# A change to a kernel

A Trainium2 kernel in Tile for eight cores. Each change is traced through the code before it is run; then its result is given, and at the end why.

## The inputs

From the reference program:

~~~python
kernel_name = 'mk_metaformer_d1_conv_nhwc256_r2_977fab'
~~~

The reference program's inputs, by name, type and shape, before any split over the cores:

~~~text
x: bfloat16 [4, 32, 32, 128]
L0_conv_w_offset: bfloat16 [3, 3, 128, 27]
L0_conv_b_offset: bfloat16 [27]
L0_conv_filt: bfloat16 [128, 128, 3, 3]
L0_ffn_gate_w: bfloat16 [128, 8]
L0_ffn_gate_b: bfloat16 [8]
L0_ffn_W1: bfloat16 [8, 128, 256]
L0_ffn_b1: bfloat16 [8, 256]
L0_ffn_W2: bfloat16 [8, 256, 128]
L0_ffn_b2: bfloat16 [8, 128]
~~~

## The kernel

This version passes the check below.

~~~python
import numpy as np
import concourse.bass as bass
from concourse import mybir
F32 = mybir.dt.float32
BF16 = mybir.dt.bfloat16
F16 = mybir.dt.float16
ALU = mybir.AluOpType
ACT = mybir.ActivationFunctionType
CORES = 8
TILES = 4
CHUNKS = 6
E = 8
def input_shard_spec():
    return {"x": (("core_a", "core_b"), None, None, None)}
def kernel(tc, ins, outs):
    nc = tc.nc
    out = outs[0]
    x = ins["x"].rearrange("b h w c -> (b h w) c")
    p = np.arange(128)
    a, w = p // 32, p % 32
    base = np.zeros((128, 27), np.float32)
    base[:, 0:9] = (a + 2)[:, None]
    base[:, 9:18] = w[:, None] + (np.arange(9) % 3)[None, :] - 1
    tie = np.tile(-1e-6 * np.arange(8, dtype=np.float32), (128, 1))
    const_np = np.concatenate(
        [
            np.eye(128, dtype=np.float32),
            base,
            np.tile(np.arange(32, dtype=np.float32), (128, 1)),
            tie,
            a[:, None],
            a[:, None] + 4,
            np.ones((128, 1)),
        ],
        axis=1,
    ).astype(np.float32)
    const_dram = nc.inline_tensor(np.ascontiguousarray(const_np), name="const_tab")
    flags_np = np.full((2, CHUNKS + 1), 1e-6, np.float32)
    flags_np[1, CHUNKS] = 16
    flags_np[0, CHUNKS] = 0
    flags_np[0, 0] = 3e38
    flags_np[1, CHUNKS - 1] = 3e38
    flags_dram = nc.inline_tensor(flags_np, name="flag_tab")
    zeros_dram = nc.inline_tensor(np.zeros((1, 1024), np.float32), name="zero_tab")
    with (
        tc.sbuf_pool(name="cst", bufs=1) as cst,
        tc.sbuf_pool(name="wk", bufs=2) as wk,
        tc.sbuf_pool(name="big", bufs=1) as big,
        tc.psum_pool(name="pA", bufs=1) as pA,
        tc.psum_pool(name="pB", bufs=4) as pB,
        tc.psum_pool(name="pO", bufs=1) as pO,
        tc.psum_pool(name="pC", bufs=2) as pC,
    ):
        nc.scalar.preload_act_table(ACT.Gelu)
        pid = nc.sync.partition_id()
        half = pid % 2
        xl = big.tile([128, CHUNKS, 128], BF16, name="xl")
        flags = cst.tile([128, CHUNKS + 1], F32, name="flags")
        cf = cst.tile([128, 198], F32, name="cf")
        woff = cst.tile([128, 9, 27], BF16, name="woff")
        boff = cst.tile([128, 27], BF16, name="boff")
        filt = cst.tile([128, 1152], BF16, name="filt")
        gw = cst.tile([128, 8], BF16, name="gw")
        gbb = cst.tile([128, 8], BF16, name="gbb")
        gwb = cst.tile([128, 8], BF16, name="gwb")
        w1b = cst.tile([128, 8, 256], BF16, name="w1b")
        b2p = cst.tile([128, 128], BF16, name="b2p")
        w1 = cst.tile([128, 8, 256], BF16, name="w1")
        w2 = cst.tile([128, 8, 2, 128], BF16, name="w2")
        warm = cst.tile([128, 512], BF16, name="warm")
        nc.vector.memset(warm[:], 0.5)
        for i in range(16):
            pw = pB.tile([128, 512], F32, name="pw", tag="B")
            nc.tensor.matmul(pw[:], lhsT=warm[:, 0:128], rhs=warm[:], start=True, stop=True)
        nc.scalar.dma_start(out=cf[:], in_=const_dram[:, :])
        nc.sync.dma_start(
            out=xl[:, 1:5, :], in_=x[bass.ds(half * 512, 512), :].rearrange("(j p) c -> p j c", p=128)
        )
        nc.sync.dma_start(
            out=xl[:, 0:6:5, :],
            in_=x[bass.ds(half * 384, 640), :].rearrange("(g p) c -> p g c", p=128)[:, 0:5:4, :],
        )
        nc.sync.dma_start(out=flags[:], in_=flags_dram[bass.ds(half, 1), :].broadcast_to([128, CHUNKS + 1]))
        nc.scalar.dma_start(out=woff[:], in_=ins["L0_conv_w_offset"].rearrange("i j c o -> c (i j) o"))
        nc.scalar.dma_start(
            out=boff[:], in_=ins["L0_conv_b_offset"].rearrange("(a o) -> a o", a=1).broadcast_to([128, 27])
        )
        nc.sync.dma_start(out=filt[:], in_=ins["L0_conv_filt"].rearrange("f c i j -> f (c i j)"))
        nc.sync.dma_start(out=w1[1:128], in_=ins["L0_ffn_W1"][:, 1:128, :].rearrange("e d h -> d e h"))
        nc.sync.dma_start(
            out=w1b[1:128],
            in_=ins["L0_ffn_W1"][:, 0:1, :].rearrange("e a h -> a e h").broadcast_to([127, 8, 256]),
        )
        nc.sync.dma_start(out=w1[0:1], in_=ins["L0_ffn_b1"].rearrange("(a e) h -> a e h", a=1))
        nc.sync.dma_start(
            out=w1b[0:1].rearrange("a e h -> a (e h)"), in_=zeros_dram[:, :].bitcast(BF16)
        )
        nc.sync.dma_start(out=gw[:], in_=ins["L0_ffn_gate_w"][:, :])
        nc.sync.dma_start(out=gwb[:], in_=ins["L0_ffn_gate_w"][0:1, :].broadcast_to([128, 8]))
        nc.sync.dma_start(
            out=gbb[:], in_=ins["L0_ffn_gate_b"].rearrange("(a o) -> a o", a=1).broadcast_to([128, 8])
        )
        nc.gpsimd.memset(b2p[:], 0.0)
        nc.sync.dma_start(out=b2p[0:8, :], in_=ins["L0_ffn_b2"][:, :])
        nc.sync.dma_start(out=w2[:], in_=ins["L0_ffn_W2"].rearrange("e (k h) d -> h e k d", k=2))
        ident = cst.tile([128, 128], F16, name="ident")
        identb = cst.tile([128, 128], BF16, name="identb")
        basec = cst.tile([128, 27], F32, name="basec")
        mhalf = cst.tile([128, 8], F32, name="mhalf")
        iota = cf[:, 155:187]
        lo_y, hi_y, ones = cf[:, 195:196], cf[:, 196:197], cf[:, 197:198]
        xT = [big.tile([128, CHUNKS, 4, 32], F16, name=f"xT{i}") for i in range(3)]
        xTr = [v[:].rearrange("c j r w -> c (j r) w") for v in xT]
        Z = [[big.tile([128, 3, 128], F16, name=f"Z{ki}_{j}") for j in range(5)] for ki in range(3)]
        filtT = cst.tile([128, 9, 128], F16, name="filtT")
        offA = big.tile([128, TILES, 27], F32, name="offA")
        off = [offA[:, t] for t in range(TILES)]
        mkA = big.tile([128, TILES, 9], F32, name="mkA")
        okA = big.tile([128, TILES, 9], F32, name="okA")
        tres = [big.tile([128, 2, 128], F32, name=f"tres{q}") for q in range(2)]
        res = big.tile([128, TILES, 128], F32, name="res")
        xn2T = [big.tile([128, 2, 128], F16, name=f"xn2T{q}") for q in range(2)]
        xn2s = [big.tile([128, 128], F16, name=f"xn2_{t}") for t in range(TILES)]
        cwp = [big.tile([128, 2, 128], F16, name=f"cwp{q}") for q in range(2)]
        cws = [big.tile([128, 2, 8], F32, name=f"cw{q}") for q in range(2)]
        w1c = cst.tile([128, 8, 256], F16, name="w1c")
        gwc = cst.tile([128, 8], F16, name="gwc")
        gbt = cst.tile([128, 8], F32, name="gbt")
        nc.gpsimd.memset(mhalf[:], -0.5)
        nc.gpsimd.memset(xTr[0][:, :, 0:1], 0.0)
        nc.gpsimd.memset(xTr[2][:, :, 31:32], 0.0)
        nc.gpsimd.tensor_copy(identb[:], cf[:, 0:128])
        GROUPS = [slice(1, 3), slice(3, 5), slice(0, 6, 5)]
        mv = [big.tile([128, 2, 2], F32, name=f"mv{g}") for g in range(3)]
        rs = [big.tile([128, 2], F32, name=f"rs{g}") for g in range(3)]
        nm = [big.tile([128, 2], F32, name=f"nm{g}") for g in range(3)]
        xn = [big.tile([128, 2, 128], F16, name=f"xn{g}") for g in range(3)]
        pxs, sts = [None] * 3, [None] * 3
        def ln_stats(g):
            xg = xl[:, GROUPS[g], :]
            st = wk.tile([128, 2, 6], F32, name="st")
            for i in range(2):
                nc.vector.bn_stats(st[:, i, :], xg[:, i, :])
            sts[g] = st
        def ln_rstd(g):
            for i in range(2):
                nc.vector.bn_aggr(mv[g][:, i, :], sts[g][:, i, :])
            if g < 2:
                nc.vector.tensor_scalar_add(rs[g][:], mv[g][:, :, 1], 1e-6)
            else:
                nc.vector.tensor_tensor(rs[g][:], mv[g][:, :, 1], flags[:, 0:6:5], ALU.add)
            nc.gpsimd.tensor_tensor(rs[g][:], rs[g][:], mhalf[:, 0:2], ALU.pow)
        def ln_norm(g, eng):
            xg = xl[:, GROUPS[g], :]
            nc.vector.scalar_tensor_tensor(nm[g][:], mv[g][:, :, 0], -1.0, rs[g][:], ALU.mult, ALU.mult)
            px = pB.tile([128, 2, 4, 32], F16, name="px", tag="B")
            for i in range(2):
                sc, bi = rs[g][:, i : i + 1], nm[g][:, i : i + 1]
                if eng is nc.scalar and i == 1:
                    nc.scalar.activation(xn[g][:, i, :], xg[:, i, :], ACT.Identity, bias=bi, scale=sc)
                else:
                    nc.vector.tensor_scalar(xn[g][:, i, :], xg[:, i, :], sc, bi, ALU.mult, ALU.add)
            for i in range(2):
                nc.tensor.transpose(px[:, i].rearrange("c r w -> c (r w)"), xn[g][:, i, :], ident[:])
            pxs[g] = px
        def ln_copy(g, copy):
            px, sl = pxs[g], GROUPS[g]
            copy(xT[0][:, sl, :, 1:32], px[:, :, :, 0:31])
            copy(xT[1][:, sl], px[:])
            copy(xT[2][:, sl, :, 0:31], px[:, :, :, 1:32])
        def filt_transposes():
            fv = filt[:].rearrange("f (c k) -> f k c", k=9)
            for g in range(3):
                pt = pB.tile([128, 3, 128], BF16, name="pt", tag="B")
                for k in range(3):
                    nc.tensor.transpose(pt[:, k, :], fv[:, 3 * g + k, :], identb[:])
                nc.scalar.copy(filtT[:, 3 * g : 3 * g + 3, :], pt[:])
        def make_off(t):
            po = pC.tile([128, 27], F32, name="po", tag="C")
            for k in range(9):
                ki, kj = divmod(k, 3)
                r = 4 * t + 3 + ki
                nc.tensor.matmul(
                    po[:],
                    lhsT=xTr[kj][:, r : r + 4, :].rearrange("c r w -> c (r w)"),
                    rhs=woff[:, k, :],
                    start=(k == 0),
                    stop=(k == 8),
                )
            nc.vector.tensor_add(off[t], po[:], basec[:])
            nc.scalar.activation(mkA[:, t], off[t][:, 18:27], ACT.Tanh, scale=0.5)
        def near_mask(t):
            nc.vector.tensor_scalar(okA[:, t], off[t][:, 0:9], lo_y, None, ALU.is_ge)
            nc.vector.scalar_tensor_tensor(okA[:, t], off[t][:, 0:9], hi_y, okA[:, t], ALU.is_le, ALU.mult)
        def make_z(j, ki):
            pz = pB.tile([128, 3, 128], F32, name="pz", tag="B")
            r = 4 * j + 1 + ki
            nc.tensor.matmul(
                pz[:],
                lhsT=xTr[1][:, r : r + 4, :].rearrange("c r w -> c (r w)"),
                rhs=filtT[:, 3 * ki : 3 * ki + 3, :],
                start=True,
                stop=True,
            )
            nc.scalar.copy(Z[ki][j][:], pz[:])
        SEQ = [1, 0, 2, 3]
        SLOT = {t: i % 2 for i, t in enumerate(SEQ)}
        dds = [big.tile([128, 9, 40], F32, name=f"dd{i}") for i in range(2)]
        mks = [big.tile([128, 9], F32, name=f"mk{i}") for i in range(2)]
        hhs = [big.tile([128, 9, 40], F16, name=f"hh{i}") for i in range(2)]
        hys = [big.tile([128, 9, 8, 2], F16, name=f"hy{i}") for i in range(2)]
        def hat_dist(t, eng, ks=slice(0, 9)):
            dd, n = dds[SLOT[t]][:, ks], ks.stop - ks.start
            eng.tensor_tensor(
                dd[:, :, 0:32],
                off[t][:, 9:18][:, ks].unsqueeze(2).to_broadcast([128, n, 32]),
                iota.unsqueeze(1).to_broadcast([128, n, 32]),
                ALU.subtract,
            )
            eng.tensor_tensor(
                dd[:, :, 32:40],
                off[t][:, 0:9][:, ks].unsqueeze(2).to_broadcast([128, n, 8]),
                iota[:, 0:8].unsqueeze(1).to_broadcast([128, n, 8]),
                ALU.subtract,
            )
            nc.scalar.activation(dd, dd, ACT.Abs)
        def hat_mask(t):
            nc.gpsimd.tensor_scalar(mkA[:, t], mkA[:, t], 0.5, 0.5, ALU.mult, ALU.add)
            nc.gpsimd.tensor_tensor(mks[SLOT[t]][:], mkA[:, t], okA[:, t], ALU.mult)
        def hat_weights(t, ks=slice(0, 9)):
            hh, hy, n = hhs[SLOT[t]][:, ks], hys[SLOT[t]][:, ks], ks.stop - ks.start
            nc.vector.tensor_scalar(hh, dds[SLOT[t]][:, ks], 1.0, -1.0, ALU.min, ALU.add)
            nc.vector.tensor_tensor(
                hy,
                hh[:, :, 32:40].unsqueeze(3).to_broadcast([128, n, 8, 2]),
                mks[SLOT[t]][:, ks].unsqueeze(2).unsqueeze(3).to_broadcast([128, n, 8, 2]),
                ALU.mult,
            )
        STEPS = [(t, ki) for t in SEQ for ki in range(3)]
        STs, pss, Ss, pcs = {}, {}, {}, {}
        def products(t, ki):
            hh, hy = hhs[SLOT[t]], hys[SLOT[t]]
            ST = wk.tile([128, 3, 8, 16, 2], F16, name="ST", bufs=4)
            for kj in (2, 0, 1):
                k = 3 * ki + kj
                eng = nc.gpsimd if kj == 2 and ki < 2 and (t, ki) != STEPS[0] else nc.vector
                eng.tensor_tensor(
                    ST[:, kj],
                    hy[:, k].unsqueeze(2).to_broadcast([128, 8, 16, 2]),
                    hh[:, k, 0:32].rearrange("p (a b) -> p a b", b=2).unsqueeze(1).to_broadcast([128, 8, 16, 2]),
                    ALU.mult,
                )
            STs[t, ki] = ST
        def transposes(t, ki):
            ps = pB.tile([128, 3, 2, 128], F16, name="ps", tag="B")
            for kj in range(3):
                for ch in range(2):
                    nc.tensor.transpose(
                        ps[:, kj, ch, :],
                        STs[t, ki][:, kj, 4 * ch : 4 * ch + 4].rearrange("p a b c -> p (a b c)"),
                        ident[:],
                    )
            s = wk.tile([128, 3, 2, 128], F16, name="S", bufs=4)
            if ki < 2:
                nc.scalar.copy(s[:], ps[:])
            else:
                nc.vector.tensor_copy(s[:], ps[:])
            Ss[t, ki] = s
        def gather(t, ki):
            if ki == 0:
                pcs[t] = pO.tile([128, 128], F32, name="pc", tag="O")
            for kj in range(3):
                for ch in range(2):
                    nc.tensor.matmul(
                        pcs[t][:],
                        lhsT=Ss[t, ki][:, kj, ch, :],
                        rhs=Z[ki][t + ch][:, kj, :],
                        start=(ki == 0 and kj == 0 and ch == 0),
                        stop=(ki == 2 and kj == 2 and ch == 1),
                    )
        ln2 = {}
        def residual(t):
            q, i = divmod(t, 2)
            nc.vector.tensor_add(tres[q][:, i, :], pcs[t][:], res[:, t, :])
        def ln2_stats(t):
            q, i = divmod(t, 2)
            tr = tres[q][:, i, :]
            st2 = wk.tile([128, 6], F32, name="st2")
            mv2 = wk.tile([128, 2], F32, name="mv2")
            nc.vector.bn_stats(st2[:], tr)
            nc.vector.bn_aggr(mv2[:], st2[:])
            rs2 = wk.tile([128, 1], F32, name="rs2")
            nc.vector.tensor_scalar_add(rs2[:], mv2[:, 1:2], 1e-5)
            nc.gpsimd.tensor_tensor(rs2[:], rs2[:], mhalf[:, 0:1], ALU.pow)
            ln2[t] = (mv2, rs2)
        def ln2_norm(t):
            q, i = divmod(t, 2)
            mv2, rs2 = ln2[t]
            nm2 = wk.tile([128, 1], F32, name="nm2")
            nc.vector.scalar_tensor_tensor(nm2[:], mv2[:, 0:1], -1.0, rs2[:], ALU.mult, ALU.mult)
            nc.vector.tensor_scalar(
                xn2s[t][:, 1:128], tres[q][:, i, 1:128], rs2[:], nm2[:], ALU.mult, ALU.add
            )
        def ln2_transpose(t):
            q, i = divmod(t, 2)
            pt2 = pA.tile([128, 128], F16, name="pt2", tag="A")
            nc.tensor.transpose(pt2[:], xn2s[t][:], ident[:])
            nc.scalar.copy(xn2T[q][:, i, :], pt2[:])
        lgs = [big.tile([128, 2, 8], F32, name=f"lg{q}") for q in range(2)]
        m8s = [big.tile([128, 2, 8], F32, name=f"m8{q}") for q in range(2)]
        ths = [big.tile([128, 2, 8], F32, name=f"th{q}") for q in range(2)]
        def gate_a(q):
            pg = pA.tile([128, 2, 8], F32, name="pg", tag="A")
            for i in range(2):
                nc.tensor.matmul(pg[:, i, :], lhsT=xn2T[q][:, i, :], rhs=gwc[:], start=True, stop=True)
            lg, m8, th = lgs[q], m8s[q], ths[q]
            nc.vector.tensor_tensor(lg[:], pg[:], gbt[:].unsqueeze(1).to_broadcast([128, 2, 8]), ALU.add)
            for i in range(2):
                nc.vector.max(m8[:, i, :], lg[:, i, :])
            z = wk.tile([128, 2, 8], F32, name="z")
            nc.vector.tensor_tensor(z[:], lg[:], m8[:, :, 0:1].to_broadcast([128, 2, 8]), ALU.subtract)
            nc.scalar.activation(th[:], z[:], ACT.Tanh, scale=0.5)
        def gate_b(q):
            lg, m8, th = lgs[q], m8s[q], ths[q]
            den = wk.tile([128, 2, 8], F32, name="den")
            nc.vector.tensor_scalar(den[:], th[:], -1.0, 1.0, ALU.mult, ALU.add)
            nc.vector.reciprocal(den[:], den[:])
            ex = wk.tile([128, 2, 8], F32, name="ex")
            nc.vector.scalar_tensor_tensor(ex[:], th[:], 1.0, den[:], ALU.add, ALU.mult)
            sm = wk.tile([128, 2], F32, name="sm")
            nc.vector.reduce_sum(sm[:], ex[:], axis=mybir.AxisListType.X)
            nc.vector.reciprocal(sm[:], sm[:])
            sel = wk.tile([128, 2, 8], F32, name="sel")
            for i in range(2):
                nc.vector.tensor_scalar(
                    sel[:, i, :], lg[:, i, :], m8[:, i, 1:2], sm[:, i : i + 1], ALU.is_ge, ALU.mult
                )
            nc.vector.tensor_mul(cws[q][:], sel[:], ex[:])
            nc.gpsimd.tensor_copy(cwp[q][:, :, 0:8], cws[q][:])
        paccs, cwTs = {}, {}
        def expert_bias(q):
            pct = pA.tile([128, 2, 128], F16, name="pct", tag="A")
            for i in range(2):
                nc.tensor.transpose(pct[:, i, :], cwp[q][:, i, :], ident[:])
            cwTs[q] = wk.tile([128, 2, 128], F16, name="cwT")
            nc.vector.tensor_copy(cwTs[q][:], pct[:])
        hs, mines = {}, {}
        def ffn_up(t, g):
            ph = pB.tile([128, 2, 2, 128], F32, name="ph", tag="B")
            for j in range(2):
                for kc in range(2):
                    nc.tensor.matmul(
                        ph[:, j, kc, :],
                        lhsT=w1c[:, 2 * g + j, 128 * kc : 128 * kc + 128],
                        rhs=xn2T[t // 2][:, t % 2, :],
                        start=True,
                        stop=True,
                    )
            h = wk.tile([128, 2, 2, 128], BF16, name="h", bufs=8)
            nc.scalar.activation(h[:], ph[:], ACT.Gelu)
            hs[t, g] = h
        def ffn_down(t, gs):
            q, i = divmod(t, 2)
            n = 2 * len(gs)
            py = pB.tile([128, n, 128], F32, name="py", tag="B")
            for j in range(n):
                h = hs[t, gs[j // 2]]
                for kc in range(2):
                    nc.tensor.matmul(
                        py[:, j, :],
                        lhsT=h[:, j % 2, kc, :],
                        rhs=w2[:, 2 * gs[0] + j, kc, :],
                        start=(kc == 0),
                        stop=(kc == 1),
                    )
            return py
        def ffn_sum(t, gs, last):
            q, i = divmod(t, 2)
            n = 2 * len(gs)
            py = ffn_down(t, gs)
            ys = wk.tile([128, n, 128], F16, name="ys", bufs=3)
            nc.vector.tensor_tensor(
                ys[:], py[:], cws[q][:, i, 2 * gs[0] : 2 * gs[0] + n].unsqueeze(2).to_broadcast([128, n, 128]), ALU.mult
            )
            for j in range(n):
                nc.tensor.matmul(
                    paccs[t][:], lhsT=ident[:], rhs=ys[:, j, :], start=False, stop=(last and j == n - 1)
                )
        ov = out.rearrange("b h w c -> (b h w) c").rearrange("(r t p) c -> p t r c", r=8, t=TILES, p=128)
        def far_samples():
            bad = big.tile([128, TILES, 9], F32, name="bad")
            nc.vector.tensor_mul(bad[:], mkA[:], okA[:])
            nc.vector.tensor_sub(bad[:], mkA[:], bad[:])
            ya = big.tile([128, TILES, 9], F32, name="ya")
            for t in range(TILES):
                for ki in range(3):
                    nc.vector.tensor_scalar(
                        ya[:, t, 3 * ki : 3 * ki + 3],
                        off[t][:, 3 * ki : 3 * ki + 3],
                        flags[:, CHUNKS : CHUNKS + 1],
                        float(ki - 3 + 4 * t),
                        ALU.add,
                        ALU.add,
                    )
            hxa = big.tile([128, TILES, 9, 32], F16, name="hxa")
            for t in range(TILES):
                dx = wk.tile([128, 9, 32], F32, name="dx")
                nc.vector.tensor_tensor(
                    dx[:],
                    off[t][:, 9:18].unsqueeze(2).to_broadcast([128, 9, 32]),
                    iota.unsqueeze(1).to_broadcast([128, 9, 32]),
                    ALU.subtract,
                )
                nc.scalar.activation(dx[:], dx[:], ACT.Abs)
                nc.vector.tensor_scalar(hxa[:, t], dx[:], 1.0, -1.0, ALU.min, ALU.add)
            with tc.For_i(0, 8) as c:
                xc = wk.tile([128, 128], BF16, name="xc")
                nc.sync.dma_start(out=xc[:], in_=x[bass.ds(c * 128, 128), :])
                stc = wk.tile([128, 6], F32, name="stc")
                mvc = wk.tile([128, 2], F32, name="mvc")
                nc.vector.bn_stats(stc[:], xc[:])
                nc.vector.bn_aggr(mvc[:], stc[:])
                rsc = wk.tile([128, 1], F32, name="rsc")
                nc.vector.tensor_scalar_add(rsc[:], mvc[:, 1:2], 1e-6)
                nc.gpsimd.tensor_tensor(rsc[:], rsc[:], mhalf[:, 0:1], ALU.pow)
                nmc = wk.tile([128, 1], F32, name="nmc")
                nc.vector.scalar_tensor_tensor(nmc[:], mvc[:, 0:1], -1.0, rsc[:], ALU.mult, ALU.mult)
                xnc = wk.tile([128, 128], F16, name="xnc")
                nc.vector.tensor_scalar(xnc[:], xc[:], rsc[:], nmc[:], ALU.mult, ALU.add)
                pxc = pA.tile([128, 128], F16, name="pxc", tag="A")
                nc.tensor.transpose(pxc[:], xnc[:], ident[:])
                xcT = wk.tile([128, 128], F16, name="xcT")
                nc.vector.tensor_copy(xcT[:], pxc[:])
                zc = wk.tile([128, 9, 128], F16, name="zc")
                for ki in range(3):
                    pz = pB.tile([128, 3, 128], F32, name="pzc", tag="B")
                    nc.tensor.matmul(
                        pz[:], lhsT=xcT[:], rhs=filtT[:, 3 * ki : 3 * ki + 3, :], start=True, stop=True
                    )
                    nc.scalar.copy(zc[:, 3 * ki : 3 * ki + 3, :], pz[:])
                for t in range(TILES):
                    dy = wk.tile([128, 9, 4], F32, name="dy")
                    nc.vector.tensor_tensor(
                        dy[:],
                        ya[:, t].unsqueeze(2).to_broadcast([128, 9, 4]),
                        iota[:, 0:4].unsqueeze(1).to_broadcast([128, 9, 4]),
                        ALU.subtract,
                    )
                    nc.scalar.activation(dy[:], dy[:], ACT.Abs)
                    nc.vector.tensor_scalar(dy[:], dy[:], 1.0, -1.0, ALU.min, ALU.add)
                    hyc = wk.tile([128, 9, 4], F16, name="hyc")
                    nc.vector.tensor_tensor(
                        hyc[:], dy[:], bad[:, t].unsqueeze(2).to_broadcast([128, 9, 4]), ALU.mult
                    )
                    pf = pC.tile([128, 128], F32, name="pf", tag="C")
                    for ki in range(3):
                        SF = wk.tile([128, 3, 4, 32], F16, name="SF")
                        for kj in range(3):
                            k = 3 * ki + kj
                            nc.vector.tensor_tensor(
                                SF[:, kj],
                                hyc[:, k].unsqueeze(2).to_broadcast([128, 4, 32]),
                                hxa[:, t, k].unsqueeze(1).to_broadcast([128, 4, 32]),
                                ALU.mult,
                            )
                        psf = pB.tile([128, 3, 128], F16, name="psf", tag="B")
                        for kj in range(3):
                            nc.tensor.transpose(
                                psf[:, kj, :], SF[:, kj].rearrange("p a b -> p (a b)"), ident[:]
                            )
                        sf = wk.tile([128, 3, 128], F16, name="sf")
                        nc.scalar.copy(sf[:], psf[:])
                        for kj in range(3):
                            k = 3 * ki + kj
                            nc.tensor.matmul(
                                pf[:], lhsT=sf[:, kj, :], rhs=zc[:, k, :], start=(k == 0), stop=(k == 8)
                            )
                    nc.vector.tensor_add(res[:, t, :], res[:, t, :], pf[:])
                nc.vector.tensor_scalar_add(ya[:], ya[:], -4.0)
        ENG = mybir.EngineType
        with tc.manual_schedule(engines={ENG.DVE, ENG.Activation, ENG.Pool, ENG.PE}):
            ln_stats(0)
            ln_rstd(0)
            ln_stats(1)
            nc.vector.tensor_copy(ident[:], cf[:, 0:128])
            ln_rstd(1)
            nc.gpsimd.tensor_tensor(basec[:], cf[:, 128:155], boff[:], ALU.add)
            ln_norm(0, nc.scalar)
            ln_copy(0, nc.scalar.copy)
            ln_stats(2)
            filt_transposes()
            ln_norm(1, nc.vector)
            ln_rstd(2)
            ln_copy(1, nc.vector.tensor_copy)
            nc.gpsimd.tensor_copy(res[:], xl[:, 1:5, :])
            make_off(1)
            hat_dist(1, nc.vector, slice(0, 3))
            hat_dist(1, nc.vector, slice(3, 9))
            near_mask(1)
            hat_mask(1)
            make_z(1, 0)
            make_z(2, 0)
            hat_weights(1, slice(0, 3))
            products(1, 0)
            hat_weights(1, slice(3, 9))
        def ffn_consts():
            tc.keep_in_program_order(nc.gpsimd.tensor_tensor(gbt[:], cf[:, 187:195], gbb[:], ALU.add))
            tc.keep_in_program_order(nc.gpsimd.tensor_tensor(gwc[:], gw[:], gwb[:], ALU.subtract))
            for t in range(TILES):
                nc.gpsimd.memset(xn2s[t][:, 0:1], 1.0)
            for q in range(2):
                nc.gpsimd.memset(cwp[q][:], 0.0)
        def make_w1c(e, eng):
            tc.keep_in_program_order(
                eng.tensor_tensor(w1c[:, e, :], w1[:, e, :], w1b[:, e, :], ALU.subtract)
            )
        cnt = cst.tile([128, 1], F32, name="cnt")
        near = cst.tile([1, 1], mybir.dt.int32, name="near")
        def count_near():
            nc.vector.reduce_sum(cnt[:], okA[:].rearrange("p t k -> p (t k)"), axis=mybir.AxisListType.X)
            pn = pA.tile([1, 1], F32, name="pn", tag="A")
            nc.tensor.matmul(pn[:], lhsT=cnt[:], rhs=ones, start=True, stop=True)
            nc.vector.tensor_copy(near[:], pn[:])
        def step(g):
            t, ki = STEPS[g]
            idx = g // 3
            nxt = SEQ[idx + 1] if idx < 3 else None
            prv = SEQ[idx - 1] if idx else None
            if g + 1 < len(STEPS):
                products(*STEPS[g + 1])
            transposes(t, ki)
            if g:
                gather(*STEPS[g - 1])
            for zj, zk in {
                0: [(1, 1), (2, 1)],
                1: [(1, 2), (2, 2), (0, 0)],
                2: [(0, 1), (0, 2)],
            }.get(g, [({1: 3, 2: 4}[idx], ki)] if idx in (1, 2) else []):
                if g == 1 and zj == 0:
                    make_off(0)
                    near_mask(0)
                    hat_dist(0, nc.gpsimd)
                    hat_mask(0)
                make_z(zj, zk)
            if g == 0:
                ln_norm(2, nc.vector)
                ln_copy(2, nc.scalar.copy)
            elif g == 1:
                make_off(2)
                make_off(3)
                hat_weights(0)
            elif g == 2:
                near_mask(2)
                near_mask(3)
                count_near()
            elif nxt is not None and ki == 0:
                hat_dist(nxt, nc.gpsimd)
                hat_mask(nxt)
            elif nxt is not None and ki == 1:
                hat_weights(nxt)
            if prv is not None:
                if ki == 1:
                    residual(prv)
                    ln2_stats(prv)
                if ki == 2:
                    ln2_norm(prv)
                    ln2_transpose(prv)
            if g == 4:
                ffn_consts()
            if 1 <= g <= 8:
                make_w1c(g - 1, nc.vector)
        def ffn_begin(t, gs):
            for g in gs:
                ffn_up(t, g)
        def ffn_first(t):
            paccs[t] = pC.tile([128, 128], F32, name="pacc", tag="C")
            nc.tensor.matmul(paccs[t][:], lhsT=cwTs[t // 2][:, t % 2, :], rhs=b2p[:], start=True, stop=False)
            ffn_sum(t, [0, 1], False)
        def ffn_end(t):
            q, i = divmod(t, 2)
            mine = big.tile([128, 128], BF16, name=f"mine{t}")
            mines[t] = mine
            if t != SEQ[-1]:
                ffn_sum(t, [2, 3], True)
                nc.vector.tensor_add(mine[:], paccs[t][:], tres[q][:, i, :])
            else:
                ffn_sum(t, [2], True)
                acc = wk.tile([128, 128], F32, name="acc")
                nc.vector.tensor_add(acc[:], paccs[t][:], tres[q][:, i, :])
                py = ffn_down(t, [3])
                for j in range(2):
                    nc.vector.scalar_tensor_tensor(
                        (mine if j else acc)[:], py[:, j, :], cws[q][:, i, 6 + j : 7 + j], acc[:], ALU.mult, ALU.add
                    )
        IF_STEP = 4
        for g in range(12):
            if g == IF_STEP:
                inside = nc.values_load(near[:], min_val=0, max_val=128 * 9 * TILES)
                with tc.If(inside < 128 * 9 * TILES):
                    far_samples()
            step(g)
            if g == 9:
                ffn_begin(1, [0])
                gate_a(0)
            if g == 10:
                ffn_begin(1, [1])
                gate_b(0)
                expert_bias(0)
            if g == 11:
                ffn_first(1)
                ffn_begin(1, [2, 3])
        gather(*STEPS[11])
        residual(3)
        ln2_stats(3)
        everys = {t: big.tile([128, CORES, 128], BF16, name=f"every{t}") for t in SEQ}
        with tc.collective(
            replica_groups=[list(range(8))], shared_outs=[everys[t][:] for t in SEQ], sems=TILES
        ) as cc:
            incs = {}
            def receive(k):
                t = SEQ[k]
                cc.wait_inc(cc.sems[k], incs[t], acquire=[everys[t][:]])
                nc.sync.dma_start(out=ov[:, t], in_=everys[t][:])
            def share(k):
                t = SEQ[k]
                incs[t] = cc.remote_dma_broadcast_einops(
                    everys[t][:], mines[t][:], remote_sem=cc.sems[k], repeat="R p f -> S p R f"
                )
            ffn_end(1)
            ln2_norm(3)
            ln2_transpose(3)
            share(0)
            ffn_begin(0, [0, 1])
            gate_a(1)
            ffn_first(0)
            gate_b(1)
            ffn_begin(0, [2, 3])
            expert_bias(1)
            ffn_end(0)
            receive(0)
            share(1)
            ffn_begin(2, [0, 1])
            ffn_first(2)
            ffn_begin(2, [2, 3])
            ffn_end(2)
            receive(1)
            share(2)
            ffn_begin(3, [0, 1])
            ffn_first(3)
            ffn_begin(3, [2, 3])
            ffn_end(3)
            receive(2)
            share(3)
            receive(3)
~~~

## The check

Each version is built for the chip and then run in the instruction-level simulator with its race detector on. The run must end, and the outputs must be finite and agree with the reference within bounds. A version can fail by a data race, a semaphore race, a deadlock, NaN or inf, wrong values, a read of memory that it has not written, or a refusal by the build. The simulator fills memory that was never written with NaN and refuses most reads of bytes that still belong to an earlier tile. Tile gives a tile its slot at its first write; tiles of one tag take their slots in the order in which the code first writes them, while other ready work may be reordered; a deadlock over slots is found when the kernel is built.

## Change 1, to the kernel above

~~~diff
--- before.py
+++ after.py
@@ -48,8 +48,7 @@
         tc.sbuf_pool(name="big", bufs=1) as big,
         tc.psum_pool(name="pA", bufs=1) as pA,
         tc.psum_pool(name="pB", bufs=4) as pB,
-        tc.psum_pool(name="pO", bufs=1) as pO,
-        tc.psum_pool(name="pC", bufs=2) as pC,
+        tc.psum_pool(name="pO", bufs=3) as pO,
     ):
         nc.scalar.preload_act_table(ACT.Gelu)
         pid = nc.sync.partition_id()
@@ -113,6 +112,8 @@
         xTr = [v[:].rearrange("c j r w -> c (j r) w") for v in xT]
         Z = [[big.tile([128, 3, 128], F16, name=f"Z{ki}_{j}") for j in range(5)] for ki in range(3)]
         filtT = cst.tile([128, 9, 128], F16, name="filtT")
+        SEQ = [1, 2, 0, 3]
+        POS = {t: divmod(i, 2) for i, t in enumerate(SEQ)}
         offA = big.tile([128, TILES, 27], F32, name="offA")
         off = [offA[:, t] for t in range(TILES)]
         mkA = big.tile([128, TILES, 9], F32, name="mkA")
@@ -176,7 +177,7 @@
                     nc.tensor.transpose(pt[:, k, :], fv[:, 3 * g + k, :], identb[:])
                 nc.scalar.copy(filtT[:, 3 * g : 3 * g + 3, :], pt[:])
         def make_off(t):
-            po = pC.tile([128, 27], F32, name="po", tag="C")
+            po = pO.tile([128, 27], F32, name="po", tag="O")
             for k in range(9):
                 ki, kj = divmod(k, 3)
                 r = 4 * t + 3 + ki
@@ -203,7 +204,6 @@
                 stop=True,
             )
             nc.scalar.copy(Z[ki][j][:], pz[:])
-        SEQ = [1, 0, 2, 3]
         SLOT = {t: i % 2 for i, t in enumerate(SEQ)}
         dds = [big.tile([128, 9, 40], F32, name=f"dd{i}") for i in range(2)]
         mks = [big.tile([128, 9], F32, name=f"mk{i}") for i in range(2)]
@@ -280,10 +280,10 @@
                     )
         ln2 = {}
         def residual(t):
-            q, i = divmod(t, 2)
+            q, i = POS[t]
             nc.vector.tensor_add(tres[q][:, i, :], pcs[t][:], res[:, t, :])
         def ln2_stats(t):
-            q, i = divmod(t, 2)
+            q, i = POS[t]
             tr = tres[q][:, i, :]
             st2 = wk.tile([128, 6], F32, name="st2")
             mv2 = wk.tile([128, 2], F32, name="mv2")
@@ -294,7 +294,7 @@
             nc.gpsimd.tensor_tensor(rs2[:], rs2[:], mhalf[:, 0:1], ALU.pow)
             ln2[t] = (mv2, rs2)
         def ln2_norm(t):
-            q, i = divmod(t, 2)
+            q, i = POS[t]
             mv2, rs2 = ln2[t]
             nm2 = wk.tile([128, 1], F32, name="nm2")
             nc.vector.scalar_tensor_tensor(nm2[:], mv2[:, 0:1], -1.0, rs2[:], ALU.mult, ALU.mult)
@@ -302,7 +302,7 @@
                 xn2s[t][:, 1:128], tres[q][:, i, 1:128], rs2[:], nm2[:], ALU.mult, ALU.add
             )
         def ln2_transpose(t):
-            q, i = divmod(t, 2)
+            q, i = POS[t]
             pt2 = pA.tile([128, 128], F16, name="pt2", tag="A")
             nc.tensor.transpose(pt2[:], xn2s[t][:], ident[:])
             nc.scalar.copy(xn2T[q][:, i, :], pt2[:])
@@ -352,7 +352,7 @@
                     nc.tensor.matmul(
                         ph[:, j, kc, :],
                         lhsT=w1c[:, 2 * g + j, 128 * kc : 128 * kc + 128],
-                        rhs=xn2T[t // 2][:, t % 2, :],
+                        rhs=xn2T[POS[t][0]][:, POS[t][1], :],
                         start=True,
                         stop=True,
                     )
@@ -360,7 +360,7 @@
             nc.scalar.activation(h[:], ph[:], ACT.Gelu)
             hs[t, g] = h
         def ffn_down(t, gs):
-            q, i = divmod(t, 2)
+            q, i = POS[t]
             n = 2 * len(gs)
             py = pB.tile([128, n, 128], F32, name="py", tag="B")
             for j in range(n):
@@ -375,7 +375,7 @@
                     )
             return py
         def ffn_sum(t, gs, last):
-            q, i = divmod(t, 2)
+            q, i = POS[t]
             n = 2 * len(gs)
             py = ffn_down(t, gs)
             ys = wk.tile([128, n, 128], F16, name="ys", bufs=3)
@@ -433,7 +433,7 @@
                 nc.vector.tensor_copy(xcT[:], pxc[:])
                 zc = wk.tile([128, 9, 128], F16, name="zc")
                 for ki in range(3):
-                    pz = pB.tile([128, 3, 128], F32, name="pzc", tag="B")
+                    pz = pA.tile([128, 3, 128], F32, name="pzc", tag="A")
                     nc.tensor.matmul(
                         pz[:], lhsT=xcT[:], rhs=filtT[:, 3 * ki : 3 * ki + 3, :], start=True, stop=True
                     )
@@ -452,57 +452,29 @@
                     nc.vector.tensor_tensor(
                         hyc[:], dy[:], bad[:, t].unsqueeze(2).to_broadcast([128, 9, 4]), ALU.mult
                     )
-                    pf = pC.tile([128, 128], F32, name="pf", tag="C")
+                    sf = wk.tile([128, 9, 128], F16, name="sf")
                     for ki in range(3):
+                        ks = slice(3 * ki, 3 * ki + 3)
                         SF = wk.tile([128, 3, 4, 32], F16, name="SF")
-                        for kj in range(3):
-                            k = 3 * ki + kj
-                            nc.vector.tensor_tensor(
-                                SF[:, kj],
-                                hyc[:, k].unsqueeze(2).to_broadcast([128, 4, 32]),
-                                hxa[:, t, k].unsqueeze(1).to_broadcast([128, 4, 32]),
-                                ALU.mult,
-                            )
-                        psf = pB.tile([128, 3, 128], F16, name="psf", tag="B")
+                        nc.vector.tensor_tensor(
+                            SF[:],
+                            hyc[:, ks].unsqueeze(3).to_broadcast([128, 3, 4, 32]),
+                            hxa[:, t, ks].unsqueeze(2).to_broadcast([128, 3, 4, 32]),
+                            ALU.mult,
+                        )
+                        psf = pA.tile([128, 3, 128], F16, name="psf", tag="A")
                         for kj in range(3):
                             nc.tensor.transpose(
                                 psf[:, kj, :], SF[:, kj].rearrange("p a b -> p (a b)"), ident[:]
                             )
-                        sf = wk.tile([128, 3, 128], F16, name="sf")
-                        nc.scalar.copy(sf[:], psf[:])
-                        for kj in range(3):
-                            k = 3 * ki + kj
-                            nc.tensor.matmul(
-                                pf[:], lhsT=sf[:, kj, :], rhs=zc[:, k, :], start=(k == 0), stop=(k == 8)
-                            )
+                        nc.scalar.copy(sf[:, ks], psf[:])
+                    pf = pA.tile([128, 128], F32, name="pf", tag="A")
+                    for k in range(9):
+                        nc.tensor.matmul(
+                            pf[:], lhsT=sf[:, k, :], rhs=zc[:, k, :], start=(k == 0), stop=(k == 8)
+                        )
                     nc.vector.tensor_add(res[:, t, :], res[:, t, :], pf[:])
                 nc.vector.tensor_scalar_add(ya[:], ya[:], -4.0)
-        ENG = mybir.EngineType
-        with tc.manual_schedule(engines={ENG.DVE, ENG.Activation, ENG.Pool, ENG.PE}):
-            ln_stats(0)
-            ln_rstd(0)
-            ln_stats(1)
-            nc.vector.tensor_copy(ident[:], cf[:, 0:128])
-            ln_rstd(1)
-            nc.gpsimd.tensor_tensor(basec[:], cf[:, 128:155], boff[:], ALU.add)
-            ln_norm(0, nc.scalar)
-            ln_copy(0, nc.scalar.copy)
-            ln_stats(2)
-            filt_transposes()
-            ln_norm(1, nc.vector)
-            ln_rstd(2)
-            ln_copy(1, nc.vector.tensor_copy)
-            nc.gpsimd.tensor_copy(res[:], xl[:, 1:5, :])
-            make_off(1)
-            hat_dist(1, nc.vector, slice(0, 3))
-            hat_dist(1, nc.vector, slice(3, 9))
-            near_mask(1)
-            hat_mask(1)
-            make_z(1, 0)
-            make_z(2, 0)
-            hat_weights(1, slice(0, 3))
-            products(1, 0)
-            hat_weights(1, slice(3, 9))
         def ffn_consts():
             tc.keep_in_program_order(nc.gpsimd.tensor_tensor(gbt[:], cf[:, 187:195], gbb[:], ALU.add))
             tc.keep_in_program_order(nc.gpsimd.tensor_tensor(gwc[:], gw[:], gwb[:], ALU.subtract))
@@ -523,9 +495,6 @@
             nc.vector.tensor_copy(near[:], pn[:])
         def step(g):
             t, ki = STEPS[g]
-            idx = g // 3
-            nxt = SEQ[idx + 1] if idx < 3 else None
-            prv = SEQ[idx - 1] if idx else None
             if g + 1 < len(STEPS):
                 products(*STEPS[g + 1])
             transposes(t, ki)
@@ -533,51 +502,68 @@
                 gather(*STEPS[g - 1])
             for zj, zk in {
                 0: [(1, 1), (2, 1)],
-                1: [(1, 2), (2, 2), (0, 0)],
-                2: [(0, 1), (0, 2)],
-            }.get(g, [({1: 3, 2: 4}[idx], ki)] if idx in (1, 2) else []):
-                if g == 1 and zj == 0:
-                    make_off(0)
-                    near_mask(0)
-                    hat_dist(0, nc.gpsimd)
-                    hat_mask(0)
+                1: [(1, 2), (2, 2)],
+                2: [(3, 0)],
+                3: [(3, 1)],
+                4: [(3, 2)],
+                5: [(0, 0)],
+                6: [(0, 1)],
+                7: [(0, 2)],
+                8: [(4, 0)],
+                9: [(4, 1)],
+                10: [(4, 2)],
+            }.get(g, []):
                 make_z(zj, zk)
-            if g == 0:
+            if g == 1:
+                hat_weights(2)
                 ln_norm(2, nc.vector)
-                ln_copy(2, nc.scalar.copy)
-            elif g == 1:
-                make_off(2)
+            elif g == 2:
+                ln_copy(2, nc.vector.tensor_copy)
+                nc.gpsimd.tensor_copy(res[:], xl[:, 1:5, :])
+            elif g == 3:
+                make_off(0)
                 make_off(3)
+                near_mask(0)
+                hat_dist(0, nc.gpsimd)
+                hat_mask(0)
+                near_mask(3)
+            elif g == 4:
+                count_near()
                 hat_weights(0)
-            elif g == 2:
-                near_mask(2)
-                near_mask(3)
-                count_near()
-            elif nxt is not None and ki == 0:
-                hat_dist(nxt, nc.gpsimd)
-                hat_mask(nxt)
-            elif nxt is not None and ki == 1:
-                hat_weights(nxt)
-            if prv is not None:
-                if ki == 1:
-                    residual(prv)
-                    ln2_stats(prv)
-                if ki == 2:
-                    ln2_norm(prv)
-                    ln2_transpose(prv)
-            if g == 4:
+            elif g == 5:
+                residual(1)
+                ln2_stats(1)
+            elif g == 6:
                 ffn_consts()
-            if 1 <= g <= 8:
-                make_w1c(g - 1, nc.vector)
+                ln2_norm(1)
+                ln2_transpose(1)
+                hat_dist(3, nc.gpsimd)
+                hat_mask(3)
+            elif g == 7:
+                hat_weights(3)
+                residual(2)
+                ln2_stats(2)
+            elif g == 8:
+                ln2_norm(2)
+                ln2_transpose(2)
+            elif g == 10:
+                residual(0)
+                ln2_stats(0)
+            elif g == 11:
+                ln2_norm(0)
+                ln2_transpose(0)
+            if 5 <= g <= 8:
+                make_w1c(2 * g - 10, nc.vector)
+                make_w1c(2 * g - 9, nc.vector)
         def ffn_begin(t, gs):
             for g in gs:
                 ffn_up(t, g)
         def ffn_first(t):
-            paccs[t] = pC.tile([128, 128], F32, name="pacc", tag="C")
-            nc.tensor.matmul(paccs[t][:], lhsT=cwTs[t // 2][:, t % 2, :], rhs=b2p[:], start=True, stop=False)
+            paccs[t] = pO.tile([128, 128], F32, name="pacc", tag="O")
+            nc.tensor.matmul(paccs[t][:], lhsT=cwTs[POS[t][0]][:, POS[t][1], :], rhs=b2p[:], start=True, stop=False)
             ffn_sum(t, [0, 1], False)
         def ffn_end(t):
-            q, i = divmod(t, 2)
+            q, i = POS[t]
             mine = big.tile([128, 128], BF16, name=f"mine{t}")
             mines[t] = mine
             if t != SEQ[-1]:
@@ -592,9 +578,40 @@
                     nc.vector.scalar_tensor_tensor(
                         (mine if j else acc)[:], py[:, j, :], cws[q][:, i, 6 + j : 7 + j], acc[:], ALU.mult, ALU.add
                     )
-        IF_STEP = 4
+        ENG = mybir.EngineType
+        early = tc.manual_schedule(engines={ENG.DVE, ENG.Activation, ENG.Pool, ENG.PE})
+        early.__enter__()
+        ln_stats(0)
+        ln_rstd(0)
+        ln_stats(1)
+        nc.vector.tensor_copy(ident[:], cf[:, 0:128])
+        ln_rstd(1)
+        nc.gpsimd.tensor_tensor(basec[:], cf[:, 128:155], boff[:], ALU.add)
+        ln_norm(0, nc.scalar)
+        ln_copy(0, nc.scalar.copy)
+        ln_stats(2)
+        ln_norm(1, nc.vector)
+        filt_transposes()
+        ln_rstd(2)
+        ln_copy(1, nc.vector.tensor_copy)
+        make_off(1)
+        hat_dist(1, nc.vector, slice(0, 3))
+        hat_dist(1, nc.vector, slice(3, 9))
+        near_mask(1)
+        hat_mask(1)
+        make_off(2)
+        hat_dist(2, nc.gpsimd)
+        make_z(1, 0)
+        make_z(2, 0)
+        near_mask(2)
+        hat_weights(1, slice(0, 3))
+        products(1, 0)
+        hat_weights(1, slice(3, 9))
+        hat_mask(2)
+        IF_STEP = 5
         for g in range(12):
             if g == IF_STEP:
+                early.__exit__(None, None, None)
                 inside = nc.values_load(near[:], min_val=0, max_val=128 * 9 * TILES)
                 with tc.If(inside < 128 * 9 * TILES):
                     far_samples()
@@ -630,19 +647,19 @@
             ln2_norm(3)
             ln2_transpose(3)
             share(0)
-            ffn_begin(0, [0, 1])
+            ffn_begin(2, [0, 1])
             gate_a(1)
-            ffn_first(0)
+            ffn_first(2)
             gate_b(1)
-            ffn_begin(0, [2, 3])
+            ffn_begin(2, [2, 3])
             expert_bias(1)
-            ffn_end(0)
+            ffn_end(2)
             receive(0)
             share(1)
-            ffn_begin(2, [0, 1])
-            ffn_first(2)
-            ffn_begin(2, [2, 3])
-            ffn_end(2)
+            ffn_begin(0, [0, 1])
+            ffn_first(0)
+            ffn_begin(0, [2, 3])
+            ffn_end(0)
             receive(1)
             share(2)
             ffn_begin(3, [0, 1])
~~~

### Trace

1. Hunks in order.
- Pools: `pC` goes and `pO` becomes `bufs=3`.
- `SEQ` becomes `[1, 2, 0, 3]`, defined earlier, and `POS` is new.
- `make_off` takes tag "O".
- Residual, ln2 and FFN helpers index by `POS`.
- `far_samples` moves its PSUM tiles to tag "A", widens `sf` to nine taps, uses one 4-D product per `ki`, and runs the nine `pf` matmuls last.
- The opening manual block moves down and is held open over steps 0 to 4 through `early.__enter__()` and `early.__exit__`.
- `step` gets a new table of work.
- `ffn_first` takes tag "O". `IF_STEP` is 5. The collective's tile order becomes 1, 2, 0, 3.

2. PSUM space. Banks: pA 1 + pB 4 + pO 3 = 8, all that the Trainium skill's PSUM page gives a partition. The largest tag A tile is now `pzc`, 3*128*4 = 1536 bytes, inside 2048. No `pC` use survives: `po`, `pf` and `pacc` are all retagged. In SBUF `sf` grows by 1536 bytes on two buffers, a small growth.

3. Can tag "O" deadlock? First writes run po1, po2, pc1 (step 1), po0, po3 (step 3), pc2 (step 4), pc0 (step 7), pc3 (step 10), pacc1 (after step 11), pacc2, pacc0, pacc3. At step 4, pc1 is still live because `residual(1)` comes at step 5. However, po0 and po3 were read by `nc.vector.tensor_add(off[t], po[:], basec[:])` in step 3, so two slots are free or freed by earlier Vector work. Slots come from a free pool, so pc2 need not take pc1's. At step 7, pc2 is live until `residual(2)` and pc1 is gone. At step 10, pc0 is live until `residual(0)`. At pacc1, only pc3 may still be held. At most two of these long-lived tiles overlap, under three slots.

4. Does program order in the manual section close a cycle over tag "B"? px1 is written in `ln_norm(1, ...)`, then three `pt` tiles come from `filt_transposes()`, then `ln_copy(1, ...)`. That is four tiles over four slots, and each `pt` is read by its own `nc.scalar.copy` at once. px2 is written at step 1. Step 2 adds one `ps` and one `pz` before `ln_copy(2, ...)`, three at most. Every slot wait therefore points backwards in the program.
`st` has two buffers: `ln_stats(2)` needs the first, read by `ln_rstd(0)` earlier. ST and S have four buffers and are consumed one step after they are written. `pn` on tag A is read by `tensor_copy(near[:], pn[:])` straight away. No cycle appears.

5. Is every Z written before its gather? Step g runs `gather(*STEPS[g - 1])` before its own `make_z`. The first trip, step 1, reads Z[0][1] and Z[0][2], made in the opening. Steps 2 and 3 read the ki=1 and ki=2 pairs, made at steps 0 and 1. Steps 4, 5 and 6 (t=2) read Z[.][3], made at 2, 3 and 4. Steps 7, 8 and 9 (t=0) read Z[.][0], made at 5, 6 and 7. Steps 10, 11 and the tail (t=3) read Z[.][4], made at 8, 9 and 10. Each is one step or more ahead.

6. Are the xT rows ready? Group 0 fills chunks 1 and 2, group 1 fills 3 and 4, group 2 fills 0 and 5. `make_off(2)` covers r = 11 through 16, chunks 2 to 4, present. `make_z(3, 2)` covers 15 to 18, chunks 3 and 4. `make_off(0)` begins at row 3 (chunk 0) and `make_off(3)` ends at row 20 (chunk 5). Both run at step 3, after `ln_copy(2, nc.vector.tensor_copy)` at step 2. `make_z(0, 0)`, rows 1 to 4, is at step 5. `ln_norm(2)` at step 1 uses `rs[2]`, written by `ln_rstd(2)` in the opening.

7. Hat slots: SLOT is 1:0, 2:1, 0:0, 3:1. `products(2, 0)` opens step 2, after `hat_weights(2)` at step 1, and `hat_dist(2)` and `hat_mask(2)` are in the opening. `products(0, 0)` opens step 5, after `hat_weights(0)` at step 4. That overwrites slot 0, last read by `products(1, 2)` in step 1. `products(3, 0)` opens step 8, after `hat_weights(3)` at step 7, and slot 1 was last read in step 4. No stale weights are read.

8. `POS` gives 1:(0,0), 2:(0,1), 0:(1,0), 3:(1,1). `gate_a(0)` after step 9 needs xn2T[0] from tiles 1 and 2, transposed at steps 6 and 8. `gate_a(1)` needs tiles 0 and 3: step 11 and the `ln2_transpose(3)` before it. Every consumer of `tres`, `cws`, `cwTs` and `xn2T` that takes a tile t now uses POS, and `paccs`, `hs` and `mines` are keyed by t. `residual(2)` at 7 follows gather (2,2) at 6, and `residual(0)` at 10 follows gather (0,2) at 9.

9. FFN constants. `ffn_consts()` opens the step 6 branch, so column 0 of `xn2s` and `gwc` precede `ln2_transpose(1)`. `make_w1c` at steps 5 to 8 gives pairs 0,1 up to 6,7, all eight, before `ffn_begin(1, [0])` after step 9.

10. Far branch. okA for tiles 1 and 2 is written in the opening, for 0 and 3 at step 3; `count_near()` is at step 4 and the If before step 5. `res` is copied at step 2, before the branch adds to it, and first read by `residual(1)` at step 5. Is mkA complete? `hat_mask(3)` is at step 6, so on this path mkA[3] would still be tanh. In the old order the If preceded step 4 and `hat_mask(3)` came at old step 6, so tile 3 stood alike there, while 0, 1 and 2 are scaled before the If in both. The path's exposure is unchanged; whether the inputs take it is not printed.

11. Inside the branch, `hyc[:, ks].unsqueeze(3)` and `hxa[:, t, ks].unsqueeze(2)` both become [128,3,4,32], three free dims as in `products`. All nine `sf` taps are written before the matmuls. With one tag A slot, pxc, pzc, psf and pf each are read before the next is written; pf opens after the last psf copy and is read by the `res` add. The start flag at k=0 clears bits only in pf's own bank, with no other open group there.

12. Collective. `share(k)` and `receive(k)` use SEQ: `ffn_end` runs 1, 2, 0, 3 before shares 0 to 3. Each `mines[t]` exists when sent, and semaphore k pairs with the same t on all cores. The special tail `t != SEQ[-1]` is still tile 3.

13. Weighing. No certain fault was found. The riskiest new access is pc2's slot at step 4 while pc1 is live; it is closed by the reads of po0 and po3 in `make_off` at step 3. The residual doubt is the long manual section and the far path. The forecast is a pass.

Verdict before the run: it passes the check (chance of passing: 82 in 100).

### Result

The version passed the check.

## Why change 1 passed

A near version deadlocked:

~~~text
concourse.bass_interp.DeadlockException: Deadlock detected!
Tile pf_623 (needed by I-544, BassTileConditionalBlock from kernel.py::618) is waiting for a slot of tag 'O' of pool 'pO' (bufs=3); only 2 of that tag's slots are held (by pc_398, pc_513), but this control-flow block can't start until as many are free as its body uses.
If the tiles on a line above must be live at the same time, raise bufs= for their tag or give some of them another tag.
Core 0, ins I-811, InstMatmult from kernel.py::258 deadlocked waiting for instruction I-796, InstMatmult from kernel.py::468 to start in instruction I-811
[cut]
~~~

From that version to this one (the hunks that bear on the fault; one other is left out):

~~~diff
--- before.py
+++ after.py
@@ -453,27 +453,25 @@
                         hyc[:], dy[:], bad[:, t].unsqueeze(2).to_broadcast([128, 9, 4]), ALU.mult
                     )
-                    pf = pO.tile([128, 128], F32, name="pf", tag="O")
+                    sf = wk.tile([128, 9, 128], F16, name="sf")
                     for ki in range(3):
+                        ks = slice(3 * ki, 3 * ki + 3)
                         SF = wk.tile([128, 3, 4, 32], F16, name="SF")
-                        for kj in range(3):
-                            k = 3 * ki + kj
-                            nc.vector.tensor_tensor(
-                                SF[:, kj],
-                                hyc[:, k].unsqueeze(2).to_broadcast([128, 4, 32]),
-                                hxa[:, t, k].unsqueeze(1).to_broadcast([128, 4, 32]),
-                                ALU.mult,
-                            )
-                        psf = pB.tile([128, 3, 128], F16, name="psf", tag="B")
+                        nc.vector.tensor_tensor(
+                            SF[:],
+                            hyc[:, ks].unsqueeze(3).to_broadcast([128, 3, 4, 32]),
+                            hxa[:, t, ks].unsqueeze(2).to_broadcast([128, 3, 4, 32]),
+                            ALU.mult,
+                        )
+                        psf = pA.tile([128, 3, 128], F16, name="psf", tag="A")
                         for kj in range(3):
                             nc.tensor.transpose(
                                 psf[:, kj, :], SF[:, kj].rearrange("p a b -> p (a b)"), ident[:]
                             )
-                        sf = wk.tile([128, 3, 128], F16, name="sf")
-                        nc.scalar.copy(sf[:], psf[:])
-                        for kj in range(3):
-                            k = 3 * ki + kj
-                            nc.tensor.matmul(
-                                pf[:], lhsT=sf[:, kj, :], rhs=zc[:, k, :], start=(k == 0), stop=(k == 8)
-                            )
+                        nc.scalar.copy(sf[:, ks], psf[:])
+                    pf = pA.tile([128, 128], F32, name="pf", tag="A")
+                    for k in range(9):
+                        nc.tensor.matmul(
+                            pf[:], lhsT=sf[:, k, :], rhs=zc[:, k, :], start=(k == 0), stop=(k == 8)
+                        )
                     nc.vector.tensor_add(res[:, t, :], res[:, t, :], pf[:])
                 nc.vector.tensor_scalar_add(ya[:], ya[:], -4.0)
~~~

The place most easily broken is the `tc.If` block of `far_samples()`, placed before step 5 while two accumulators are live. `pcs[1]` was finished at step 3, but `residual(1)` reads it only in step 5. `pcs[2]` was opened by step 4's `gather` and is read by `residual(2)` in step 7. So two of tag O's three slots are held across the block.

The message states the deciding rule: the block "can't start until as many are free as its body uses". The near version had `pf = pO.tile([128, 128], F32, name="pf", tag="O")` in the body, and the message lists `pc_398` and `pc_513` as holding two of three slots. One free slot did not suffice, so the body's demand was likely two or more. The tiles' releases come after the block, while the block waits for them. The later matmul I-811 waiting for I-796 is likely that cycle on the TensorE queue.

The passing line is `pf = pA.tile([128, 128], F32, name="pf", tag="A")`. Tag A has one slot, but its last tile before the block, `pn`, was read by `nc.vector.tensor_copy(near[:], pn[:])`, and `pt2` comes only at step 6. The nine-tap `sf` lets every `psf` be copied out before `pf` is first written, so one slot serves the body.

On a chip. No chip run of this version is shown, and a pass in the simulator leaves that open.

The trace in hindsight. The forecast was right. The trace did not reach the risk the near version shows: step 3 counted tag O only across ordinary steps, and never asked what the conditional block needs free while `pc1` and `pc2` are held. Step 11 did close the body's own use of one tag A slot, and step 4 noted that `pn` is read at once; together they nearly close it.

Step 13 is false in "The riskiest new access is pc2's slot at step 4": the riskier point is the block's entry between steps 4 and 5, closed by `pf` using tag A.

Step 10's doubt stands: at the block `mkA` of tile 3 lacks `hat_mask(3)`, in the kernel before the change and in the passing version alike. No printed line shows whether the far path ran, so the pass does not settle it.

To carry over. When a Tile kernel's conditional block is moved or pools are merged, list the tiles held across the block per tag and check that the slots left free cover what the block's body uses.
